# Mixture-of-experts stage: token statistics, scale computation and normalisation moved earlier in the software pipeline

A Trainium2 kernel in raw Bass, reviewed for correctness before it was run.

## The reference

~~~python
import numpy as np
import jax
import jax.numpy as jnp
def _softmax(x, axis=-1):
    return jax.nn.softmax(x, axis=axis)
def _gelu(x):
    return jax.nn.gelu(x, approximate=True)
def _silu(x):
    return jax.nn.silu(x)
def _sigmoid(x):
    return jax.nn.sigmoid(x)
def _layernorm(x, axis=-1, eps=1e-5):
    m = jnp.mean(x, axis=axis, keepdims=True)
    v = jnp.var(x, axis=axis, keepdims=True)
    return (x - m) / jnp.sqrt(v + eps)
def _scatter_add(tgt, idx, src, axis=0):
    return tgt.at[idx].add(src)
def _segment_sum(src, seg, n):
    return jax.ops.segment_sum(src, seg, n)
kernel_name = 'mk_metaformer_d1_conv_nhwc128_33ce8d'
def setup_inputs(seed: int = 0):
    np.random.seed(seed)
    _w = jnp.asarray
    def _rec_inputs():
        import jax
        import jax.numpy as jnp
        _gk = jax.random.key(seed)
        x = -0.0004039 + 1 * jax.random.normal(jax.random.fold_in(_gk, 1), (4, 192, 128, 128), jnp.float32)
        return x
    x = _rec_inputs()
    def _L0_conv_setup():
        import jax, jax.numpy as jnp
        import numpy as np
        B, C, H, W = (4, 192, 128, 128)
        HEADS, QK_DIM = (6, 192)
        DH, DW = (16, 16)
        STEP_H, STEP_W = (DH - 2, DW - 2)
        EPS = 1e-05
        def _starts(size, step, win):
            return np.array([min(i, size - win) for i in range(0, size + step - win, step)], dtype=np.int64)
        TOPS = _starts(H, STEP_H, DH)
        LEFTS = _starts(W, STEP_W, DW)
        NH, NW = (len(TOPS), len(LEFTS))
        N = NH * NW
        ROW = TOPS[:, None] + np.arange(DH)
        COL = LEFTS[:, None] + np.arange(DW)
        COUNT = np.zeros((H, W), dtype=np.float32)
        for t in TOPS:
            for l in LEFTS:
                COUNT[t:t + DH, l:l + DW] += 1.0
        COUNT = jnp.asarray(COUNT)
        key = jax.random.key(seed)
        ks = jax.random.split(key, 4)
        x = jax.random.normal(ks[0], (B, C, H, W), dtype=jnp.float32)
        Wq = jax.random.normal(ks[1], (QK_DIM, C), dtype=jnp.float32) * 0.02
        Wk = jax.random.normal(ks[2], (QK_DIM, C), dtype=jnp.float32) * 0.02
        Wv = jax.random.normal(ks[3], (C, C), dtype=jnp.float32) * 0.02
        ln_gamma = jnp.ones((C,), dtype=jnp.float32)
        ln_beta = jnp.zeros((C,), dtype=jnp.float32)
        return {'x': x, 'Wq': Wq, 'Wk': Wk, 'Wv': Wv, 'ln_gamma': ln_gamma, 'ln_beta': ln_beta}
    _L0_conv_all = _L0_conv_setup()
    _L0_conv_in = {k: v for k, v in _L0_conv_all.items() if k in ('Wq', 'Wk', 'Wv', 'ln_gamma', 'ln_beta', )}
    del _L0_conv_all
    def _L0_ffn_setup():
        import jax, jax.numpy as jnp
        import numpy as np
        B, N, D, C, E, K = (8, 8192, 128, 128, 8, 2)
        key = jax.random.key(seed)
        k0, k1, k2 = jax.random.split(key, 3)
        x = jax.random.normal(k0, (B, N, D), dtype=jnp.float32)
        router_w = jax.random.normal(k1, (D, E), dtype=jnp.float32) * 0.05
        router_b = jnp.zeros((E,), dtype=jnp.float32)
        expert_w = jax.random.normal(k2, (E, D, C), dtype=jnp.float32) * (1.0 / np.sqrt(D))
        expert_b = jnp.zeros((E, C), dtype=jnp.float32)
        return {'x': x, 'router_w': router_w, 'router_b': router_b, 'expert_w': expert_w, 'expert_b': expert_b}
    _L0_ffn_all = _L0_ffn_setup()
    _L0_ffn_in = {k: v for k, v in _L0_ffn_all.items() if k in ('router_w', 'router_b', 'expert_w', 'expert_b', )}
    del _L0_ffn_all
    return {
        "x": x,
        "L0_conv_Wq": _L0_conv_in["Wq"],
        "L0_conv_Wk": _L0_conv_in["Wk"],
        "L0_conv_Wv": _L0_conv_in["Wv"],
        "L0_conv_ln_gamma": _L0_conv_in["ln_gamma"],
        "L0_conv_ln_beta": _L0_conv_in["ln_beta"],
        "L0_ffn_router_w": _L0_ffn_in["router_w"],
        "L0_ffn_router_b": _L0_ffn_in["router_b"],
        "L0_ffn_expert_w": _L0_ffn_in["expert_w"],
        "L0_ffn_expert_b": _L0_ffn_in["expert_b"],
    }
def reference(x, L0_conv_Wq, L0_conv_Wk, L0_conv_Wv, L0_conv_ln_gamma, L0_conv_ln_beta, L0_ffn_router_w, L0_ffn_router_b, L0_ffn_expert_w, L0_ffn_expert_b):
    import jax
    import jax.numpy as jnp
    def _L0_conv_ref(x, Wq, Wk, Wv, ln_gamma, ln_beta):
        import jax, jax.numpy as jnp
        import numpy as np
        B, C, H, W = (4, 192, 128, 128)
        HEADS, QK_DIM = (6, 192)
        DH, DW = (16, 16)
        STEP_H, STEP_W = (DH - 2, DW - 2)
        EPS = 1e-05
        def _starts(size, step, win):
            return np.array([min(i, size - win) for i in range(0, size + step - win, step)], dtype=np.int64)
        TOPS = _starts(H, STEP_H, DH)
        LEFTS = _starts(W, STEP_W, DW)
        NH, NW = (len(TOPS), len(LEFTS))
        N = NH * NW
        ROW = TOPS[:, None] + np.arange(DH)
        COL = LEFTS[:, None] + np.arange(DW)
        COUNT = np.zeros((H, W), dtype=np.float32)
        for t in TOPS:
            for l in LEFTS:
                COUNT[t:t + DH, l:l + DW] += 1.0
        COUNT = jnp.asarray(COUNT)
        r = ROW[:, None, :, None]
        c = COL[None, :, None, :]
        win = x[:, :, r, c]
        lx = win.transpose(0, 2, 3, 4, 5, 1)
        lx = lx.reshape(B * N, DH * DW, C)
        mu = jnp.mean(lx, axis=-1, keepdims=True)
        var = jnp.mean((lx - mu) ** 2, axis=-1, keepdims=True)
        lx = (lx - mu) * jax.lax.rsqrt(var + EPS) * ln_gamma + ln_beta
        q = jnp.einsum('bsc,qc->bsq', lx, Wq)
        k = jnp.einsum('bsc,qc->bsq', lx, Wk)
        v = jnp.einsum('bsc,vc->bsv', lx, Wv)
        S = DH * DW
        dq = QK_DIM // HEADS
        dv = C // HEADS
        q = q.reshape(B * N, S, HEADS, dq).transpose(0, 2, 1, 3)
        k = k.reshape(B * N, S, HEADS, dq).transpose(0, 2, 1, 3)
        v = v.reshape(B * N, S, HEADS, dv).transpose(0, 2, 1, 3)
        scale = QK_DIM ** (-0.5)
        attn = jnp.einsum('bhsd,bhtd->bhst', q, k) * scale
        attn = jax.nn.softmax(attn, axis=-1)
        out = jnp.einsum('bhst,bhtd->bhsd', attn, v)
        out = out.transpose(0, 2, 1, 3).reshape(B * N, S, C)
        out = out.reshape(B, NH, NW, DH, DW, C).transpose(0, 5, 1, 2, 3, 4)
        acc = jnp.zeros_like(x).at[:, :, r, c].add(out)
        return acc / COUNT[None, None]
    def _L0_ffn_ref(x, router_w, router_b, expert_w, expert_b):
        import jax, jax.numpy as jnp
        import numpy as np
        B, N, D, C, E, K = (8, 8192, 128, 128, 8, 2)
        router_probs = jax.nn.softmax(x @ router_w + router_b, axis=-1)
        top_p, top_i = jax.lax.top_k(router_probs, K)
        top_p = top_p / jnp.sum(top_p, axis=-1, keepdims=True)
        expert_out = jnp.einsum('bnd,edc->bnec', x, expert_w) + expert_b
        gathered = jnp.take_along_axis(expert_out, top_i[..., None], axis=2)
        return jnp.einsum('bnk,bnkc->bnc', top_p, gathered)
    def _gn(v, G=32, eps=1e-5):
        B_, H_, W_, C_ = v.shape
        g = v.reshape(B_, H_, W_, G, C_ // G)
        m = jnp.mean(g, axis=(1, 2, 4), keepdims=True)
        s = jnp.var(g, axis=(1, 2, 4), keepdims=True)
        return ((g - m) / jnp.sqrt(s + eps)).reshape(v.shape)
    def _ln_c(v, eps=1e-6):
        m = jnp.mean(v, axis=-1, keepdims=True)
        s = jnp.var(v, axis=-1, keepdims=True)
        return (v - m) / jnp.sqrt(s + eps)
    def _ln_t(v, eps=1e-5):
        m = jnp.mean(v, axis=-1, keepdims=True)
        s = jnp.var(v, axis=-1, keepdims=True)
        return (v - m) / jnp.sqrt(s + eps)
    def _to_tokens(v):
        B_, H_, W_, C_ = v.shape
        return v.reshape(B_, H_ * W_, C_)
    def _from_tokens(t, like):
        return t.reshape(like.shape)
    x = x + _L0_conv_ref(_ln_c(x), L0_conv_Wq, L0_conv_Wk, L0_conv_Wv, L0_conv_ln_gamma, L0_conv_ln_beta)
    t = _to_tokens(x)
    t = t + _L0_ffn_ref(_ln_t(t), L0_ffn_router_w, L0_ffn_router_b, L0_ffn_expert_w, L0_ffn_expert_b)
    x = _from_tokens(t, x)
    return x
_drawn_inputs = setup_inputs
def setup_inputs(seed=0):
    import zlib
    import numpy as np
    out = dict(_drawn_inputs(seed))
    spreads = {'L0_conv_ln_gamma': (1.0, 0.2),
     'L0_conv_ln_beta': (0.0, 0.329),
     'L0_ffn_router_b': (0.0, 0.1),
     'L0_ffn_expert_b': (0.0, 0.1)}
    factors = {'L0_conv_Wq': 4.171, 'L0_conv_Wk': 4.371}
    for name, (base, spread) in spreads.items():
        noise = np.random.default_rng([zlib.crc32(name.encode()), seed]).standard_normal(out[name].shape)
        drawn = base * np.exp(spread * noise) if base else spread * noise
        out[name] = jnp.asarray(drawn.astype(out[name].dtype))
    for name, factor in factors.items():
        out[name] = (out[name] * factor).astype(out[name].dtype)
    return out
~~~

## The kernel before

This version passed the check below.

Parts that the change does not touch are left out, as marked.

~~~python
from contextlib import ExitStack
import concourse.bass as bass
from concourse import mybir
F32 = mybir.dt.float32
F32R = mybir.dt.float32r
ACT = mybir.ActivationFunctionType
ALU = mybir.AluOpType
AX = mybir.AxisListType
B, C, H, W = 4, 192, 128, 128
HEADS = 6
HD = C // HEADS
CH = 96
NCH = C // CH
HC = CH // HD
WIN, STEP = 16, 14
NWIN = (H - WIN) // STEP + 1
BANDS = B * NWIN
SEQ = WIN * WIN
BODY = 2 * NWIN
TURNS = BANDS // 2
QROWS = 4
SCALE = float(C) ** -0.5
EPS_ROW, EPS_PIX = 1e-6, 1e-5
STATS_AT, TURN_AT, BACK_AT = 0, 1, 2
JOBS = ("qk01", "max_rows", "turn0", "turn1", "qk2", "v", "back0", "back1")
RSTD_STEPS = 9
EDGE = 2 * WIN
STEPS_A_TURN = 2 * (QROWS * 2 * RSTD_STEPS + 3 * NWIN + 2 + NCH)
def groups_beside(k, first):
    q = k % NWIN - first
    return q if 0 <= q < QROWS else None
# ... lines 32 to 57 left out
JOB, JOBS_A_TURN = job_table()
def wait(engine, sem, value):
    if isinstance(value, int) and value <= 0:
        return
# ... lines 62 to 87 left out
def attention(nc, x, wq, wk, wv, gamma, beta, x2, turns=TURNS):
    x_v = x.rearrange("b (n c) h w -> b c n (h w)", n=NCH)
    x2_v = x2.rearrange("b (n c) h w -> b c n (h w)", n=NCH)
    with ExitStack() as ctx:
        def sb(name, shape, dt=F32):
            return ctx.enter_context(nc.sbuf_tensor(name, shape, dt))
        def sem(name):
            return ctx.enter_context(nc.semaphore(name))
# ... lines 96 to 125 left out
        ps_s = [ctx.enter_context(nc.psum_tensor(f"ps_s{i}", [128, 512], F32)) for i in range(2)]
        ps_t = [ctx.enter_context(nc.psum_tensor(f"ps_t{i}", [128, 512], F32)) for i in range(2)]
        ps_w = [ctx.enter_context(nc.psum_tensor(f"ps_w{i}", [128, 512], F32)) for i in range(2)]
        ps_o = ctx.enter_context(nc.psum_tensor("ps_o", [128, 512], F32))
        ps_r = ctx.enter_context(nc.psum_tensor("ps_r", [128, 512], F32))
# ... lines 131 to 246 left out
        def pe_steps(pe):
            def scores(turn, k, h):
                v = BODY * turn + k
                slot = st[k % 3]
                if h == 0:
                    wait(pe, st_in[k % 3], 192 * (6 * turn + k // 3 + 1))
                wait(pe, s_maxed[h % 2], 3 * v + h // 2)
                for half in range(2):
                    mm = pe.matmul(ps_s[h % 2][:, half * SEQ:(half + 1) * SEQ],
# ... lines 256 to 258 left out
            def scores_t(turn, k, h):
                v = BODY * turn + k
                slot = st[k % 3]
                if h == 0:
                    pe.wait_ge(max_in, 16 * (v + 1))
                wait(pe, exp_done[h % 2], 3 * v + h // 2)
                for half in range(2):
                    mm = pe.matmul(ps_t[h % 2][:, half * SEQ:(half + 1) * SEQ],
# ... lines 267 to 269 left out
            def weigh(turn, k, n, half):
                v = BODY * turn + k
                heads = range(HC * n, HC * (n + 1))
                if half == 0:
                    for h in heads:
                        wait(pe, exp_done[h % 2], 3 * v + h // 2 + 1)
                    if n == 0:
                        wait(pe, o_ready, v)
                        wait(pe, ln_done, v)
                for bank in (ps_o, ps_r):
                    for a, h in enumerate(heads):
# ... lines 281 to 286 left out
            def take(key, turn):
                bank, before = job(key, turn)
                wait(pe, w_free[bank], before)
                return bank, ps_w[bank]
            def max_turn(key, turn, k):
# ... lines 292 to 352 left out
        with nc.Block() as block:
# ... lines 354 to 414 left out
            def _(act):
# ... lines 416 to 420 left out
                def exponentials(turn, k, h):
                    v = BODY * turn + k
                    act.wait_ge(t_full, HEADS * v + h + 1)
                    wait(act, pv_done[h // HC], v)
                    act.activation(prob[:, h, :], ps_t[h % 2][:], ACT.Exp, scale=SCALE
                                   ).then_inc(exp_done[h % 2], 1)
                def copy_max(key, turn, k):
                    bank, ps = full(key, turn)
                    wait(act, max_in, 16 * (BODY * turn + k - 1))
                    act.activation(max_rows[:, k % 2, :], ps[0:2 * HEADS, 0:128], ACT.Copy
                                   ).then_inc(w_free[bank], 1)
# ... lines 432 to 454 left out
                def qk_upper(key, turn, k, chunks):
                    v = BODY * turn + k
                    bank, ps = full(key, turn)
                    if chunks[0] == 0:
                        u = k - 2
                        wait(act, st_in[u % 3], 192 * (6 * turn + u // 3 + 1))
                    for i, c in enumerate(chunks):
                        last = act.activation(nat[:, k % 2, 0, c, :], ps[:, i * SEQ:(i + 1) * SEQ], ACT.Identity,
                                              bias=qk_bias[:, c:c + 1])
                    last.then_inc(qk_hi_done, 1)
                def reciprocals(turn, k):
                    v = BODY * turn + k
                    act.wait_ge(pv_done[0], v + 1)
                    act.wait_ge(pv_done[1], v + 1)
                    wait(act, o_ready, v)
                    act.activation(rinv[:], ps_r[0:CH, :], ACT.Ln).then_inc(ln_done, 1)
                    act.wait_ge(ln_done, v + 1)
# ... lines 472 to 515 left out
            def _(dve):
# ... lines 517 to 556 left out
                def values(key, turn, k):
                    bank, before = job(key, turn)
                    dve.wait_ge(w_full[bank], before + 1)
                    wait(dve, pv_done[1], BODY * turn + k - 2)
                    dve.tensor_tensor(
                        v_sb[:, k % 3, :, :], ps_w[bank][:].rearrange("p (a c) -> p a c", a=2)[:, :, 0:C],
# ... lines 563 to 569 left out
                def output(turn, k):
                    v = BODY * turn + k
                    dve.wait_ge(rinv_ready, v + 1)
                    wait(dve, added[k % 2], 9 * turn + k // 2)
                    dve.tensor_tensor(o_sb[:, k % 2, :, :], ps_o[0:CH, :].rearrange("p (n s) -> p n s", n=NCH),
                                      rinv[:].rearrange("p (n s) -> p n s", n=NCH), ALU.mult).then_inc(o_ready, 1)
# ... lines 576 to 616 left out
            def _(sp):
                def stack(turn, k):
# ... lines 619 to 624 left out
                    if not isinstance(turn, int):
                        done, *counts = (sp.to_reg(c) for c in (done, *(c for _, c in waits)))
                        waits = [(s, c) for (s, _), c in zip(waits, counts)]
                    for s, c in waits:
                        sp.wait_ge(s, c)
                    wait(sp, t_full, done)
                    for part, lower_of in ((0, ()), (1, (0, 1)), (2, (2, 3))):
                        for blk in range(4):
                            lo = 1 if blk in lower_of else 0
                            sp.dma_start(st[k % 3][part * HD:(part + 1) * HD, 3 * blk:3 * blk + 3, :].bitcast(F32),
                                         nat[blk * HD:(blk + 1) * HD, k % 2, lo, :, :].bitcast(F32)
# ... lines 636 to 641 left out
                def load_rows(turn, band, q):
                    group = 2 * QROWS * turn + QROWS * band + q
                    if not isinstance(group, int) or group >= 2:
                        sp.wait_ge(pix_counts, group - 1)
                    m = (2 * turn + band) % BANDS
# ... lines 647 to 669 left out
            def _(pool):
# ... lines 671 to 674 left out
                def settle(stand_alone=False):
                    turn = count[1]
                    (wait_alone if stand_alone else wait)(
                        pool, pool_step, count[0] if turn is None else count[0] + STEPS_A_TURN * turn)
                def row_scales(group, q):
                    pool.wait_ge(row_counts, group + 1)
                    wait(pool, y_low, group)
                    wait(pool, y_high, group)
                    t = [row_tmp[:, i, :] for i in range(5)]
                    variances(pool, done, settle, row_stats[:, q % 2, :, :], t[0:3], W, EPS_ROW)
                    rstd(pool, done, settle, t[0:3], t[3], t[4], minus_half[0:CH, 0:NCH * QROWS]
                         ).then_inc(row_ready, 1)
                def pixel_scales(group, q):
                    pool.wait_ge(pix_counts, group + 1)
                    wait(pool, pix_ready, group)
                    t = [pix_tmp[:, i, :] for i in range(3)]
                    variances(pool, done, settle, pix_stats[:, q % 2, :, :], t, C, EPS_PIX)
                    rstd(pool, done, settle, t, pix_scale[:, q % 2, 0, :], pix_scale[:, q % 2, 1, :],
                         minus_half[:, 0:QROWS]).then_inc(pix_ready, 1)
                def add_window(turn, k):
# ... lines 695 to 698 left out
                    if w == 0:
                        edges = o_rows[:, :, STEP:WIN]
                    elif w == NWIN - 1:
                        edges = o_rows[:, :, 0:2]
                    else:
                        edges = bass.AP(tensor=o_rows.tensor, offset=o_rows.offset,
                                        ap=[list(o_rows.ap[0]), [WIN, NCH * WIN], [STEP, 2], [1, 2]])
# ... lines 706 to 741 left out
                def next_rows(turn, par):
                    wait(pool, stored[par], 32 * (turn + 1 - par))
                    m = (2 * turn + 2 - par) % BANDS
                    pool.dma_start(acc[:, par, :, :],
# ... lines 746 to 754 left out
                with pool.Fori(0, turns) as turn:
                    count[1] = turn
                    for k in range(BODY):
                        first, rows = groups_beside(k, STATS_AT), groups_beside(k, TURN_AT)
                        if k % NWIN == 0:
                            edge_weights(turn, k)
                        if first not in (None, 0):
                            row_scales(next_group(turn, k, first)[0], first)
                        if rows is not None:
                            pixel_scales(next_group(turn, k, rows)[0], rows)
                        add_window(turn, k)
                        if k % NWIN == 1:
                            next_rows(turn, 1 - k // NWIN)
                        if k % NWIN == NWIN - 1:
                            row_scales(next_group(turn, k + 1, 0)[0], 0)
                            finish_band(turn, k)
                    assert count[0] == ahead + STEPS_A_TURN
                for par in range(2):
                    pool.wait_ge(stored[par], 32 * turns)
E, TOP = 8, 2
D = W
TOKENS = B * C * H
TILE = 128
TILES = 8
HALF = TILES // 2
BATCHES = TOKENS // (TILE * TILES)
RING = 4
MOE_TURNS = BATCHES // RING
EPS_TOKEN = 1e-5
ON_DVE = 4
SPLITS = 3
AUX_JOBS = ("turn0", "turn1", "logits0", "logits1", "by_token", "gates", "bias0", "bias1")
AUX_AT = (0, 0, 1, 1, 2, 6, 7, 7)
AUX = 4
SUMS = 4
CHOOSE_AT, CHOOSE_STEPS = 3, 12
STATISTICS_AT = 2
NORM_AT = 5
GATE_STEPS = 9
MOE_STEPS_A_TURN = RING * (2 * TILES + RSTD_STEPS)
def experts(nc, x2, router_w, router_b, expert_w, expert_b, out, turns=MOE_TURNS):
    tok_in = x2.rearrange("b c h w -> (b c h) w").rearrange("(n p t) w -> n p (t w)", p=TILE, t=TILES)
    tok_out = out.rearrange("b c h w -> (b c h) w").rearrange("(n p t) w -> n p (t w)", p=TILE, t=TILES)
    with ExitStack() as ctx:
        def sb(name, shape, dt=F32):
            return ctx.enter_context(nc.sbuf_tensor(name, shape, dt))
        def sem(name):
            return ctx.enter_context(nc.semaphore(name))
        t_in = sb("t_in", [TILE, RING, TILES, D])
        t_norm = sb("t_norm", [TILE, 2, TILES, D])
        t_hi = sb("t_hi", [D, 2, TILES * TILE], F32R)
        t_lo = sb("t_lo", [D, 2, TILES * TILE], F32R)
        base = sb("base", [TILE, 2, TILES, D])
        part = sb("part", [TILE, SUMS, ON_DVE, D])
        scaled = sb("scaled", [TILE, SUMS, E - ON_DVE, D])
        t_out = sb("t_out", [TILE, 2, TILES, D])
        e_hi = sb("e_hi", [D, E, D], F32R)
        e_lo = sb("e_lo", [D, E, D], F32R)
        e_raw = sb("e_raw", [D, E, D])
        r_raw = sb("r_raw", [D, TILE])
        r_hi = sb("r_hi", [D, TILE], F32R)
        r_lo = sb("r_lo", [D, TILE], F32R)
# ... lines 817 to 823 left out
        minus_half = sb("minus_half2", [TILE, TILES])
        counts = sb("counts", [TILE, 2, TILES, 6])
        stat_tmp = sb("stat_tmp", [TILE, 3, TILES])
        t_scale = sb("t_scale", [TILE, 2, 2, TILES])
# ... lines 828 to 839 left out
        ps_y = [[ctx.enter_context(nc.psum_tensor(f"ps_y{i}{j}", [TILE, 512], F32)) for j in range(2)]
                for i in range(2)]
        ps_a = [ctx.enter_context(nc.psum_tensor(f"ps_a{i}", [128, 512], F32)) for i in range(AUX)]
# ... lines 843 to 883 left out
                                  ).then_inc(set_step, 1)
                dve.wait_ge(set_step, 2)
                dve.tensor_tensor(b_stack[:], b_raw[:, 1, :], b_cut[:, 0, :].bitcast(F32), ALU.add)
        t_landed = [sem(f"t_landed{i}") for i in range(RING)]
        counted = sem("counted")
        scale_ready = sem("scale_ready")
        norm_done = sem("norm_done")
        hi_done = sem("hi_done")
        aux_full = [sem(f"aux_full{i}") for i in range(AUX)]
        aux_free = [sem(f"aux_free{i}") for i in range(AUX)]
        gap_ready = sem("gap_ready")
        gap_exp = sem("gap_exp")
        gates_ready = sem("gates_ready")
        y_full = sem("y_full")
        dve_read = [sem(f"dve_read{i}") for i in range(2)]
        act_read = [sem(f"act_read{i}") for i in range(2)]
        summed = [sem(f"summed{i}") for i in range(SUMS)]
        moe_step = sem("moe_step")
        gate_step = sem("gate_step")
        sum_step = sem("sum_step")
        out_stored = [sem(f"out_stored{i}") for i in range(2)]
        def aux(turn, j, name):
            i = AUX_JOBS.index(name)
            return i % AUX, 2 * (RING * turn + j) + i // AUX
        def counts_before(turn, j):
            n = RING * turn + j
            return n if isinstance(n, int) and n < 2 else TILES * (n - 2) + 2
        def jobs_at(t):
            return [i for i, at in enumerate(AUX_AT) if at == t]
        def tiles_before(turn, j, t):
            return HALF * (RING * turn + j) + t // 2
        def sums_before(turn, j, t):
            return TILES // SUMS * (RING * turn + j) + t // SUMS
        with nc.Block() as block:
            @block.sync
            def _(sp):
                def load(turn, j, address):
                    bank, before = aux(turn, j - RING, "bias1")
                    wait(sp, aux_free[bank], before + 1)
                    sp.dma_start(t_in[:, j % RING, :, :].rearrange("p t w -> p (t w)"), tok_in[address]
                                 ).then_inc(t_landed[j % RING], 16)
                for j in range(3):
                    load(0, j, j)
                with sp.Fori(0, turns) as turn:
                    for j in range(RING):
                        load(turn, j + 3, (RING * turn + j + 3) % BATCHES)
                        for q in range(2):
                            for i in range(SUMS):
                                sp.wait_ge(summed[i], sums_before(turn, j, HALF * (q + 1) + i))
                            sp.dma_start(tok_out[RING * turn + j][:, q * HALF * D:(q + 1) * HALF * D],
                                         t_out[:, j % 2, q * HALF:(q + 1) * HALF, :].rearrange("p t w -> p (t w)")
# ... lines 935 to 940 left out
            def _(pe):
                def take(turn, j, name):
                    bank, before = aux(turn, j, name)
                    wait(pe, aux_free[bank], before)
                    return bank, ps_a[bank]
                def turn_half(turn, j, half):
                    n = RING * turn + j
# ... lines 948 to 983 left out
                def expert_tile(turn, j, t):
                    wait(pe, dve_read[t % 2], tiles_before(turn, j, t))
                    wait(pe, act_read[t % 2], tiles_before(turn, j, t))
                    cols = slice(t * TILE, (t + 1) * TILE)
                    for tt, ws in ((t_hi, (e_hi, e_lo)), (t_lo, (e_hi,))):
                        for w in ws:
                            for b in range(2):
                                mm = pe.matmul(ps_y[t % 2][b][:], tt[:, j % 2, cols],
                                               w[:, 4 * b:4 * b + 4, :].rearrange("p e c -> p (e c)"),
                                               start=(tt is t_hi and w is e_hi), stop=(tt is t_lo))
                    mm.then_inc(y_full, 1)
                def job(turn, j, i):
                    name = AUX_JOBS[i]
                    if name.startswith("turn"):
                        turn_half(turn, j, i)
                    elif name.startswith("logits"):
                        logits_half(turn, j, i - 2)
                    elif name == "by_token":
                        by_token(turn, j)
                    elif name == "gates":
                        turn_gates(turn, j)
                    else:
                        bias_half(turn, j, i - 6)
                for i in range(len(AUX_JOBS)):
# ... lines 1008 to 1015 left out
            def _(act):
                act.preload_act_table_set("natural_log_exp_and_others")
                def full(turn, j, name):
                    bank, before = aux(turn, j, name)
                    act.wait_ge(aux_full[bank], before + 1)
                    return bank, ps_a[bank]
                def normalise(turn, j, tiles):
                    n = RING * turn + j
                    act.wait_ge(scale_ready, n + 1)
                    for t in tiles:
                        last = act.activation(t_norm[:, j % 2, t, :], t_in[:, j % RING, t, :], ACT.Identity,
                                              scale=t_scale[:, j % 2, 0, t:t + 1], bias=t_scale[:, j % 2, 1, t:t + 1])
                    if TILES - 1 in tiles:
                        last.then_inc(norm_done, 1)
                def job(turn, j, i):
                    name = AUX_JOBS[i]
                    n = RING * turn + j
                    if name.startswith("turn"):
                        bank, ps = full(turn, j, name)
                        act.activation(t_hi[:, j % 2, i * 512:(i + 1) * 512], ps[:], ACT.Copy).then_inc(hi_done, 1)
                    elif name.startswith("logits"):
                        bank, ps = full(turn, j, name)
                        act.activation(logits_t[:, (i - 2) * 512:(i - 1) * 512], ps[0:E, :], ACT.Identity,
                                       bias=r_bias[:]).then_inc(aux_free[bank], 1)
                    elif name == "gates":
                        bank, ps = full(turn, j, name)
                        act.activation(gate_t[:].rearrange("p h t -> p (h t)"), ps[0:stack, 0:2 * TILE], ACT.Copy
                                       ).then_inc(aux_free[bank], 1)
                def gap_exponential(turn, j):
                    act.wait_ge(gap_ready, RING * turn + j + 1)
                    act.activation(gap[:, 1, :], gap[:, 0, :], ACT.Exp).then_inc(gap_exp, 1)
                def weigh(turn, j, t):
                    n = TILES * (RING * turn + j) + t
                    act.wait_ge(y_full, n + 1)
                    wait(act, summed[t % SUMS], sums_before(turn, j, t))
                    for e in range(ON_DVE, E):
                        last = act.activation(scaled[:, t % SUMS, e - ON_DVE, :],
                                              ps_y[t % 2][1][:, (e - ON_DVE) * D:(e - ON_DVE + 1) * D], ACT.Copy,
                                              scale=gate[:, j % 2, t, e:e + 1])
                    last.then_inc(act_read[t % 2], 1)
                normalise(0, 0, range(TILES))
                for i in range(len(AUX_JOBS)):
                    job(0, 0, i)
                    if AUX_JOBS[i] == "by_token":
                        gap_exponential(0, 0)
                normalise(0, 1, range(TILES))
                share = -(-TILES // (TILES - NORM_AT))
                with act.Fori(0, turns) as turn:
                    for j in range(RING):
                        for t in range(TILES):
                            weigh(turn, j, t)
                            if t == CHOOSE_AT:
                                gap_exponential(turn, j + 1)
                            for i in jobs_at(t):
                                job(turn, j + 1, i)
                            if t >= NORM_AT:
                                first = share * (t - NORM_AT)
                                normalise(turn, j + 2, range(first, min(first + share, TILES)))
            @block.vector
            def _(dve):
                def statistics(turn, j, tiles):
                    if 0 in tiles:
                        dve.wait_ge(t_landed[j % RING], 16 * (turn + j // RING + 1))
                    for t in tiles:
                        last = dve.bn_stats(counts[:, j % 2, t, :], t_in[:, j % RING, t, :])
                    last.then_inc(counted, 1)
                def choose(turn, j, step):
                    n = RING * turn + j
                    before = GATE_STEPS * n
                    if step == 0:
                        bank, jobs = aux(turn, j, "by_token")
                        dve.wait_ge(aux_full[bank], jobs + 1)
                        dve.tensor_copy(logits[:].rearrange("p t e -> p (t e)"), ps_a[bank][:, 0:TILES * E]
                                        ).then_inc(aux_free[bank], 1)
                    elif step == 1:
                        bank, jobs = aux(turn, j, "by_token")
                        wait_alone(dve, aux_free[bank], jobs + 1)
                        for t in range(TILES):
                            last = dve.max(top[:, t, :], logits[:, t, :])
                        last.then_inc(gate_step, 1)
                    elif step == 2:
                        dve.wait_ge(gate_step, before + 1)
                        dve.tensor_tensor(gap[:, 0, :], top[:, :, 1], top[:, :, 0], ALU.subtract
                                          ).then_inc(gap_ready, 1)
                        for t in range(TILES):
                            last = dve.max_index(top_at[:, t, :], top[:, t, :], logits[:, t, :])
                        last.then_inc(gate_step, 1)
                    elif step == 3:
                        dve.wait_ge(gate_step, before + 2)
                        dve.tensor_copy(top_no[:], top_at[:, :, 0:TOP].rearrange("p t k -> p k t")
                                        ).then_inc(gate_step, 1)
                    elif step == 4:
                        dve.wait_ge(gate_step, before + 3)
                        for k in range(TOP):
                            dve.tensor_tensor(chosen[:, k, :, :], number[:], wide(top_no[:, k, :]), ALU.is_equal)
                    elif step == 5:
                        dve.wait_ge(gap_exp, n + 1)
                        dve.tensor_scalar(gap[:, 2, :], gap[:, 1, :], 1.0, None, ALU.add).then_inc(gate_step, 1)
                    elif step == 6:
                        dve.wait_ge(gate_step, before + 4)
                        dve.reciprocal(gap[:, 3, :], gap[:, 2, :]).then_inc(gate_step, 1)
                    elif step == 7:
                        dve.wait_ge(gate_step, before + 5)
                        dve.tensor_tensor(gate2[:], gap[:, 1, :], gap[:, 3, :], ALU.mult)
                        dve.tensor_tensor(chosen[:, 0, :, :], chosen[:, 0, :, :], wide(gap[:, 3, :]), ALU.mult
                                          ).then_inc(gate_step, 1)
                    elif step == 8:
                        dve.wait_ge(gate_step, before + 6)
                        dve.tensor_tensor(chosen[:, 1, :, :], chosen[:, 1, :, :], wide(gate2[:]), ALU.mult
                                          ).then_inc(gate_step, 1)
                    elif step == 9:
                        dve.wait_ge(gate_step, before + 7)
                        dve.tensor_tensor(gate[:, j % 2, :, :], chosen[:, 0, :, :], chosen[:, 1, :, :], ALU.add
                                          ).then_inc(gate_step, 1)
                    elif step == 10:
                        dve.wait_ge(gate_step, before + 8)
                        dve.tensor_copy(gate_cut[:], gate[:, j % 2, :, :]).then_inc(gate_step, 1)
                    else:
                        dve.wait_ge(gate_step, before + 9)
                        dve.tensor_copy(gate_parts[:, :, 0, :], gate_cut[:].bitcast(F32))
# ... lines 1136 to 1138 left out
                def wide(a):
                    return a.unsqueeze(2).broadcast_to([TILE, TILES, E])
                def job(turn, j, i):
                    name = AUX_JOBS[i]
                    n = RING * turn + j
                    bank, before = aux(turn, j, name)
                    if name.startswith("turn"):
                        dve.wait_ge(hi_done, 2 * n + i + 1)
                        cols = slice(i * 512, (i + 1) * 512)
                        dve.tensor_tensor(t_lo[:, j % 2, cols], ps_a[bank][:], t_hi[:, j % 2, cols].bitcast(F32),
                                          ALU.subtract).then_inc(aux_free[bank], 1)
                    elif name.startswith("bias"):
                        half = i - 6
                        tiles = slice(half * HALF, (half + 1) * HALF)
                        dve.wait_ge(aux_full[bank], before + 1)
                        dve.tensor_tensor(base[:, j % 2, tiles, :], ps_a[bank][:].rearrange("p (t c) -> p t c", t=HALF),
                                          t_in[:, j % RING, tiles, :], ALU.add).then_inc(aux_free[bank], 1)
                def weigh(turn, j, t, e):
                    n = TILES * (RING * turn + j) + t
                    if e == 0:
                        before = base[:, j % 2, t, :]
                        dve.wait_ge(y_full, n + 1)
                        wait(dve, summed[t % SUMS], sums_before(turn, j, t))
                        if t in (0, HALF):
                            bank, jobs = aux(turn, j, f"bias{t // HALF}")
                            dve.wait_ge(aux_free[bank], jobs + 1)
                    else:
                        before = part[:, t % SUMS, e - 1, :]
                        dve.wait_ge(sum_step, (ON_DVE - 1) * n + e)
                    ins = dve.scalar_tensor_tensor(
                        out=part[:, t % SUMS, e, :], in0=ps_y[t % 2][0][:, e * D:(e + 1) * D],
                        scalar=gate[:, j % 2, t, e:e + 1], in1=before, op0=ALU.mult, op1=ALU.add)
                    if e < ON_DVE - 1:
                        ins.then_inc(sum_step, 1)
                    else:
                        ins.then_inc(dve_read[t % 2], 1)
                statistics(0, 0, range(TILES))
                statistics(0, 1, range(TILES))
                for i in range(len(AUX_JOBS)):
                    job(0, 0, i)
                    if AUX_JOBS[i] == "by_token":
                        for step in range(CHOOSE_STEPS):
                            choose(0, 0, step)
                with dve.Fori(0, turns) as turn:
                    for j in range(RING):
                        for t in range(TILES):
                            jobs = jobs_at(t)
                            for e in range(ON_DVE):
                                weigh(turn, j, t, e)
                                if CHOOSE_AT <= t < CHOOSE_AT + CHOOSE_STEPS // ON_DVE:
                                    choose(turn, j + 1, ON_DVE * (t - CHOOSE_AT) + e)
                                elif (t, e) < (0, 2) or t == 1 or (t, e) < (2, 2) and t == 2:
                                    statistics(turn, j + 2, (ON_DVE * t + e - 2 * min(t, 1),))
                                elif e >= 2 and t in (0, TILES - 1):
                                    job(turn, j + 1, jobs[e - 2])
            @block.gpsimd
            def _(pool):
                count = [0, None]
                def done(ins):
                    ins.then_inc(moe_step, 1)
                    count[0] += 1
                def settle(stand_alone=False):
                    turn = count[1]
                    (wait_alone if stand_alone else wait)(
                        pool, moe_step, count[0] if turn is None else count[0] + MOE_STEPS_A_TURN * turn)
                stat = [stat_tmp[:, i, :] for i in range(3)]
                def batch_variances(turn, j):
                    wait(pool, counted, counts_before(turn, j + 1))
                    wait(pool, scale_ready, RING * turn + j)
                    variances(pool, done, settle, counts[:, j % 2, :, :], stat, D, EPS_TOKEN)
                def batch_scales(turn, j):
                    rstd(pool, done, settle, stat, t_scale[:, j % 2, 0, :], t_scale[:, j % 2, 1, :], minus_half[:]
                         ).then_inc(scale_ready, 1)
                def steps_so_far():
                    return count[0] + MOE_STEPS_A_TURN * count[1]
                def add_pairs(turn, j, t):
                    s = scaled[:, t % SUMS, :, :]
                    pool.wait_ge(act_read[t % 2], tiles_before(turn, j, t) + 1)
                    done(pool.tensor_tensor(s[:, 0:2, :], s[:, 0:2, :], s[:, 2:4, :], ALU.add))
                    return steps_so_far()
                def add_halves(turn, j, t, paired):
                    s = scaled[:, t % SUMS, :, :]
                    pool.wait_ge(moe_step, paired)
                    done(pool.tensor_tensor(s[:, 0, :], s[:, 0, :], s[:, 1, :], ALU.add))
                    return steps_so_far()
                def add_dve_part(turn, j, t, halved):
                    pool.wait_ge(moe_step, halved)
                    pool.wait_ge(dve_read[t % 2], tiles_before(turn, j, t) + 1)
                    if t == 0:
                        wait(pool, out_stored[j % 2], 32 * (2 * turn + j // 2))
                    pool.tensor_tensor(t_out[:, j % 2, t, :], scaled[:, t % SUMS, 0, :], part[:, t % SUMS, ON_DVE - 1, :],
                                       ALU.add).then_inc(summed[t % SUMS], 1)
                for j in range(2):
                    batch_variances(0, j)
                    batch_scales(0, j)
                ahead = count[0]
                with pool.Fori(0, turns) as turn:
                    count[1] = turn
                    for j in range(RING):
                        halved = None
                        for t in range(TILES):
                            paired = add_pairs(turn, j, t)
                            if t > 0:
                                add_dve_part(turn, j, t - 1, halved)
                            halved = add_halves(turn, j, t, paired)
                            if t == STATISTICS_AT:
                                batch_variances(turn, j + 2)
                            elif t == STATISTICS_AT + 1:
                                batch_scales(turn, j + 2)
                        add_dve_part(turn, j, TILES - 1, halved)
                    assert count[0] == ahead + MOE_STEPS_A_TURN
_INS = ['x', 'L0_conv_Wq', 'L0_conv_Wk', 'L0_conv_Wv', 'L0_conv_ln_gamma', 'L0_conv_ln_beta',
        'L0_ffn_router_w', 'L0_ffn_router_b', 'L0_ffn_expert_w', 'L0_ffn_expert_b']
_OUT = (B, C, H, W)
def metaformer(nc, x, wq, wk, wv, gamma, beta, router_w, router_b, expert_w, expert_b, out):
    mixed = nc.dram_tensor("mixed", (B + 1, C, H, W), F32).ap()
    attention(nc, x, wq, wk, wv, gamma, beta, mixed)
    experts(nc, mixed, router_w, router_b, expert_w, expert_b, out)
def kernel(**inputs):
    import numpy as _np
    import concourse.bacc as _bacc
    from concourse import mybir as _mybir
    from concourse.bass_utils import run_bass_kernel_spmd as _run
    nc = _bacc.Bacc("TRN2", target_bir_lowering=False, num_devices=1)
    arrays, args = {}, []
    for name in _INS:
        a = _np.ascontiguousarray(inputs[name])
        arrays[f"in_{name}_dram"] = a
        args.append(nc.dram_tensor(f"in_{name}_dram", a.shape, _mybir.dt.from_np(a.dtype), kind="ExternalInput").ap())
    args.append(nc.dram_tensor("out_0_dram", _OUT, _mybir.dt.float32, kind="ExternalOutput").ap())
    metaformer(nc, *args)
    r = _run(nc, [arrays], core_ids=[0])
    return r.results[0]["out_0_dram"]
~~~

## The change

The change starts each batch's layer-norm pipeline earlier. The Vector engine computes statistics for the first six tiles of batch j + 3 at the end of batch j and the last two tiles of batch j + 2 at the start of batch j. GpSimd can then compute the scales at tile steps 1 and 2, and the Scalar engine can normalise at steps 3 to 5. Every `bn_stats` now increments `counted`, so batch n is complete at a plain count of `TILES * (n + 1)`.

~~~diff
--- before.py
+++ after.py
@@ -787,10 +787,11 @@
 AUX_AT = (0, 0, 1, 1, 2, 6, 7, 7)
 AUX = 4
 SUMS = 4
 CHOOSE_AT, CHOOSE_STEPS = 3, 12
-STATISTICS_AT = 2
-NORM_AT = 5
+SCALES_AT = 1
+STATS_AHEAD = 6
+NORM_AT = 3
 GATE_STEPS = 9
 MOE_STEPS_A_TURN = RING * (2 * TILES + RSTD_STEPS)
 def experts(nc, x2, router_w, router_b, expert_w, expert_b, out, turns=MOE_TURNS):
     tok_in = x2.rearrange("b c h w -> (b c h) w").rearrange("(n p t) w -> n p (t w)", p=TILE, t=TILES)
@@ -904,11 +905,8 @@
         out_stored = [sem(f"out_stored{i}") for i in range(2)]
         def aux(turn, j, name):
             i = AUX_JOBS.index(name)
             return i % AUX, 2 * (RING * turn + j) + i // AUX
-        def counts_before(turn, j):
-            n = RING * turn + j
-            return n if isinstance(n, int) and n < 2 else TILES * (n - 2) + 2
         def jobs_at(t):
             return [i for i, at in enumerate(AUX_AT) if at == t]
         def tiles_before(turn, j, t):
             return HALF * (RING * turn + j) + t // 2
@@ -1058,28 +1056,27 @@
                     job(0, 0, i)
                     if AUX_JOBS[i] == "by_token":
                         gap_exponential(0, 0)
                 normalise(0, 1, range(TILES))
-                share = -(-TILES // (TILES - NORM_AT))
+                share = 3
                 with act.Fori(0, turns) as turn:
                     for j in range(RING):
                         for t in range(TILES):
                             weigh(turn, j, t)
                             if t == CHOOSE_AT:
                                 gap_exponential(turn, j + 1)
                             for i in jobs_at(t):
                                 job(turn, j + 1, i)
-                            if t >= NORM_AT:
-                                first = share * (t - NORM_AT)
+                            first = share * (t - NORM_AT)
+                            if 0 <= first < TILES:
                                 normalise(turn, j + 2, range(first, min(first + share, TILES)))
             @block.vector
             def _(dve):
                 def statistics(turn, j, tiles):
-                    if 0 in tiles:
+                    if 0 == tiles[0]:
                         dve.wait_ge(t_landed[j % RING], 16 * (turn + j // RING + 1))
                     for t in tiles:
-                        last = dve.bn_stats(counts[:, j % 2, t, :], t_in[:, j % RING, t, :])
-                    last.then_inc(counted, 1)
+                        dve.bn_stats(counts[:, j % 2, t, :], t_in[:, j % RING, t, :]).then_inc(counted, 1)
                 def choose(turn, j, step):
                     n = RING * turn + j
                     before = GATE_STEPS * n
                     if step == 0:
@@ -1173,8 +1170,9 @@
                     else:
                         ins.then_inc(dve_read[t % 2], 1)
                 statistics(0, 0, range(TILES))
                 statistics(0, 1, range(TILES))
+                statistics(0, 2, range(STATS_AHEAD))
                 for i in range(len(AUX_JOBS)):
                     job(0, 0, i)
                     if AUX_JOBS[i] == "by_token":
                         for step in range(CHOOSE_STEPS):
@@ -1186,10 +1184,12 @@
                             for e in range(ON_DVE):
                                 weigh(turn, j, t, e)
                                 if CHOOSE_AT <= t < CHOOSE_AT + CHOOSE_STEPS // ON_DVE:
                                     choose(turn, j + 1, ON_DVE * (t - CHOOSE_AT) + e)
-                                elif (t, e) < (0, 2) or t == 1 or (t, e) < (2, 2) and t == 2:
-                                    statistics(turn, j + 2, (ON_DVE * t + e - 2 * min(t, 1),))
+                                elif t == 0 and e < 2:
+                                    statistics(turn, j + 2, (STATS_AHEAD + e,))
+                                elif t == TILES - 2 or t == TILES - 1 and e < 2:
+                                    statistics(turn, j + 3, (ON_DVE * (t - TILES + 2) + e,))
                                 elif e >= 2 and t in (0, TILES - 1):
                                     job(turn, j + 1, jobs[e - 2])
             @block.gpsimd
             def _(pool):
@@ -1202,9 +1202,9 @@
                     (wait_alone if stand_alone else wait)(
                         pool, moe_step, count[0] if turn is None else count[0] + MOE_STEPS_A_TURN * turn)
                 stat = [stat_tmp[:, i, :] for i in range(3)]
                 def batch_variances(turn, j):
-                    wait(pool, counted, counts_before(turn, j + 1))
+                    pool.wait_ge(counted, TILES * (RING * turn + j + 1))
                     wait(pool, scale_ready, RING * turn + j)
                     variances(pool, done, settle, counts[:, j % 2, :, :], stat, D, EPS_TOKEN)
                 def batch_scales(turn, j):
                     rstd(pool, done, settle, stat, t_scale[:, j % 2, 0, :], t_scale[:, j % 2, 1, :], minus_half[:]
@@ -1240,11 +1240,11 @@
                             paired = add_pairs(turn, j, t)
                             if t > 0:
                                 add_dve_part(turn, j, t - 1, halved)
                             halved = add_halves(turn, j, t, paired)
-                            if t == STATISTICS_AT:
+                            if t == SCALES_AT:
                                 batch_variances(turn, j + 2)
-                            elif t == STATISTICS_AT + 1:
+                            elif t == SCALES_AT + 1:
                                 batch_scales(turn, j + 2)
                         add_dve_part(turn, j, TILES - 1, halved)
                     assert count[0] == ahead + MOE_STEPS_A_TURN
 _INS = ['x', 'L0_conv_Wq', 'L0_conv_Wk', 'L0_conv_Wv', 'L0_conv_ln_gamma', 'L0_conv_ln_beta',
~~~

## The check

The check is the build for the chip, then a run in the instruction-level simulator with its race detector on. The run must end, and the outputs must be finite and agree with the reference within bounds. The ways it can end:

A. it passes
B. a data race: two accesses to the same memory (SBUF, PSUM or DRAM) that nothing orders, a PSUM bank conflict among them
C. a semaphore race: a wait that different increments can meet, or an increment or clear that is not ordered with a wait and can change what the wait sees
D. deadlock or hang: instructions wait on each other for ever, whether the build finds the cycle, the simulator stops, or the run times out
E. NaN or inf turns up in an output or on the way
F. wrong values: finite, but they differ from the reference by more than the check allows
G. a read of memory that was never written or still holds another tile's data, or an access out of bounds
H. the build refuses the kernel: no space, an operand or instruction that the hardware rules do not allow, or a check of the builder such as low-precision accumulation
I. the chip stops the program with an error

## The review, before the run

**`counts`, steady state.** The buffer has two slots, indexed `j % 2`. Vector writes it with `bn_stats` and GpSimd reads it in `batch_variances`.
- In trip j, tiles 0–5 of batch j + 3 go into slot (j + 1) % 2, last read by `batch_variances` for batch j + 1.
- Earlier in that trip, at t = 0, Vector runs `job(turn, j + 1, ...)`, which does `dve.wait_ge(hi_done, 2 * n + i + 1)`.
- `hi_done` follows the PE turn, `norm_done`, and ACT's `act.wait_ge(scale_ready, n + 1)`. GpSimd raises `scale_ready` only after those variances, so the overwrite is ordered.
- Tiles 6–7 of batch j + 2 at t = 0 go into slot j % 2. The `hi_done` waits for batch j, made in the previous trip or the prologue, cover them.

**`counts`, prologue.** The new line `statistics(0, 2, range(STATS_AHEAD))` stands before the loop that runs `job(0, 0, i)`.
- Batch 2 uses slot 2 % 2 = 0, so it overwrites `counts[:, 0, 0:6, :]`, which holds batch 0's statistics.
- GpSimd reads that slot in `batch_variances(0, 0)` once `counted` reaches 8.
- After the eighth increment Vector waits only for `t_landed[1]` and `t_landed[2]` before it writes slot 0 again.
- Those loads do not depend on GpSimd. In `load`, j = 1 and j = 2 give negative `aux_free` targets, which `wait` skips.
- The first Vector wait that implies GpSimd has read batch 0 is `hi_done >= 1` in `job(0, 0, 0)`, which comes after the six writes.
- The old code wrote batch 2's statistics inside the loop, after that wait. The move removed the only order.

The eight `bn_stats` of batch 1 and the wait for batch 2's load probably give GpSimd time to finish its reads. The values may therefore be right, but elapsed time is not an order, and a race detector should report this write after read. This line deserves the least trust.

**`counted`.** Vector is the only producer and increments in order: 8, 16, 22 in the prologue, 24 after trip 0's t = 0, then 30 at its end. Batch n is complete at 8(n + 1), matching the new wait. GpSimd's highest target is 8 × 98 = 784 and Vector reaches 790. Safe.

**`t_landed` and `t_in`.** The test `0 == tiles[0]` waits at the first tile of each batch. Tiles 6 and 7 follow on the same engine. Loads cover batches 0 to 98 and the last statistics are for batch 98. SP issues the load for j + 3 after batch j − 1 is summed, so Vector's wait at t = 6 of trip j can be met. The slot's old readers finish before `bias1` of batch j − 1 frees it. Safe.

**Deadlock.** ACT at t = 3 waits for scales that GpSimd produces at t = 2. GpSimd needs ACT tiles up to 2, Vector tiles up to 1, and the statistics written at Vector's t = 0. No cycle.

**`t_scale`.** GpSimd rewrites slot j % 2 at t = 2 of trip j, after `act_read` waits that follow ACT's normalisation of batch j. Safe.

**`t_norm`.** ACT rewrites slot j % 2 from t = 3. The PE turned batch j in the previous trip, and ACT has waited for `aux_full` of both halves. Safe.

**Coverage.** `share = 3` gives tiles 0–2, 3–5 and 6–7 at t = 3, 4, 5, and `norm_done` fires once. Vector's branches give two plus six statistics per trip, twelve choose steps and four jobs. Shapes and numerics are unchanged.

**GpSimd step counts.** Two adds for each of eight tiles plus nine scale steps per batch are unchanged, so the `moe_step` targets and the final assertion hold.

Chances: A 0.07, B 0.85, C 0.03, D 0.02, E 0.005, F 0.015, G 0.005, H 0.003, I 0.002.

Forecast: B

## The result

The version failed with a data race.

~~~text
RaceCondition: Single-core race (core 0)
WRITE(counts) without proper synchronization with prior op READ(counts) which is Pool instruction #4549, but this WRITE is only synchronized with Pool instructions through #4547.
Prior Instruction I-9825 :  PL TensorTensor out=[dt.float32@stat_tmp_set+8:[[24, 128], [1, 8]]] in=[dt.float32@counts_set+1:[[96, 128], [6, 8]], dt.float32@counts_set+4:[[96, 128], [6, 8]]] op=AluOpType.subtract  update:S[moe_step]++1
Current Instruction I-8759 : DVE BNStats wait:S[t_landed2]>=16 out=[dt.float32@counts_set:[[96, 128], [1, 6]]] in=[dt.float32@t_in_set+2048:[[4096, 128], [1, 128]]]  update:S[counted]++1
~~~

## The repair

A later version passed the same check. Against the failing version:

~~~diff
--- before.py
+++ after.py
@@ -1067,18 +1067,19 @@
                             for i in jobs_at(t):
                                 job(turn, j + 1, i)
                             first = share * (t - NORM_AT)
                             if 0 <= first < TILES:
                                 normalise(turn, j + 2, range(first, min(first + share, TILES)))
             @block.vector
             def _(dve):
                 def statistics(turn, j, tiles):
                     if 0 == tiles[0]:
+                        wait(dve, scale_ready, RING * turn + j - 1)
                         dve.wait_ge(t_landed[j % RING], 16 * (turn + j // RING + 1))
                     for t in tiles:
                         dve.bn_stats(counts[:, j % 2, t, :], t_in[:, j % RING, t, :]).then_inc(counted, 1)
                 def choose(turn, j, step):
                     n = RING * turn + j
                     before = GATE_STEPS * n
                     if step == 0:
                         bank, jobs = aux(turn, j, "by_token")
                         dve.wait_ge(aux_full[bank], jobs + 1)
~~~

## Why

The fault is the added prologue line `statistics(0, 2, range(STATS_AHEAD))`. `statistics` writes `counts[:, j % 2, t, :]`, so batch 2 shares slot 0 with batch 0. Nothing between the write of batch 0's statistics and the line makes Vector wait for GpSimd to finish reading them.

**Reading the message**
- A partition of `counts` holds 2 × 8 × 6 = 96 floats. The write starts at offset 0 and covers six, which is slot 0, tile 0.
- A partition of `t_in` holds 4 × 8 × 128 = 4096 floats. The input offset 2048 is 2 × 8 × 128, which is ring slot 2, tile 0.
- The wait is `S[t_landed2]>=16`, from `16 * (turn + j // RING + 1)` with turn 0 and j = 2. Inside the loop, ring slot 2 is first waited for with `j + 3` = 6, so with at least 32. The instruction is therefore the first of the six prologue writes.
- The GpSimd read takes offsets 1 and 4 with step 6 and count 8. Its last index is 46, so it stays in slot 0 and covers all eight tiles of batch 0. It belongs to the variance computation of `batch_variances(0, 0)`.

**Order of events**
1. Vector writes batch 0 and raises `counted` to 8, which meets `pool.wait_ge(counted, TILES * (RING * turn + j + 1))` for batch 0. That wait orders Vector's write before GpSimd's read, and nothing more.
2. Vector goes on to batch 1 in slot 1, raising `counted` to 16. Its waits are on `t_landed[1]` and `t_landed[2]`, which loads raise. Within this block those loads wait for nothing from GpSimd.
3. Vector writes batch 2 into slot 0. The detector finds it ordered after GpSimd only through #4547, while the read is #4549.

The first later wait that implies the read is over is `dve.wait_ge(hi_done, 2 * n + i + 1)` in `job(0, 0, 0)`. It comes after the six writes. Before the change, batch 2's first statistics stood inside the loop, behind that wait.

**The repair**
The one added line is `wait(dve, scale_ready, RING * turn + j - 1)`, made at tile 0 of a batch. For batches 0 and 1 the targets are −1 and 0, which `wait` skips. For batch 2 the target is 1. GpSimd raises `scale_ready` to 1 at the end of `batch_scales(0, 0)`, which it runs after `batch_variances(0, 0)` on the results of those reads. The write now follows the reads, so this cures the fault; it does not merely quiet the detector.

It cannot close a cycle in the prologue, because what GpSimd needs from Vector to get there is `counted` at 8, which batch 0's statistics have already raised. Tiles 6 and 7 of batch 2 come later on the same engine and are covered too.

Inside the loop the same line waits for batch j + 1's scales before batch j + 3 takes that batch's slot of `counts`. The `hi_done` wait at t = 0 of that trip already implies this, so the loop use looks redundant. No run of a repair with the wait in the prologue alone is shown. The new `counted` totals, `share = 3`, `SCALES_AT` and `NORM_AT` are left unchanged by the repair, and that version passed, so they did not cause the failure.

**Not settled**
What #4548 is and what gave the order through #4547 are not shown. The run reports the read as the prior operation, which suggests that this pair did not by itself corrupt a value there. The outputs of the failing version are not shown.

## On a chip

It could do harm: the Trainium skill's page "Trainium Architecture — The Big Picture" says that engines run in parallel, synchronise only through semaphores, and that unsynchronised access to the same memory is a real hazard. If GpSimd were late, it could compute the layer-norm scales of up to six of batch 0's eight tiles wholly or partly from batch 2's statistics, which would give wrong output, most likely finite, and nothing in the code shown would report it. How often GpSimd would be that late, behind eight `bn_stats` of batch 1 and the loads, nothing shown measures.

## The review in hindsight

The forecast was right, and so were the line and the pair of accesses. The step that decided it was the list of Vector's waits between the two uses of the slot: "After the eighth increment Vector waits only for `t_landed[1]` and `t_landed[2]` before it writes slot 0 again." It then checked that those loads do not depend on GpSimd, which closed the indirect path, and found the first covering wait, `hi_done >= 1`, after the six writes.

Treating the prologue apart from the steady state mattered. In the loop the `hi_done` wait covers the overwrite, and a review that stopped there would have called `counts` safe. The review also kept apart a write that probably comes late enough from a write that is ordered, and the report, with the read as the prior operation, agrees with that. No real flaw shows in the parts that the evidence reaches.

## What to carry to other kernels

When a producer is moved further ahead in a software pipeline, list for each slot of its buffer the last reader of the old contents and the wait that puts the new write after it. A semaphore that says the data is written does not say the reader has finished; a reused slot whose reader is another engine needs a wait, direct or through other engines, that follows something the reader raises once its reads are complete. Check the prologue separately, because a wait that covers the overwrite in the loop may stand after it there.
